# A change to a kernel

A Trainium2 kernel in Tile. Each change is traced through the code before it is run; then its result is given, and at the end why.

## The inputs

The reference program's inputs, by name, type and shape:

~~~text
x: float32 [6250, 128]
src: int32 [206250]
dst: int32 [206250]
edge_attr_48: float32 [206250, 48]
L0_gnn_w_self: float32 [128, 128]
L0_gnn_w_neigh: float32 [128, 128]
L0_gnn_b_neigh: float32 [128]
L1_gnn_Wl: float32 [128, 128]
L1_gnn_bl: float32 [128]
L1_gnn_Wr: float32 [128, 128]
L1_gnn_gn_weight: float32 [128]
L1_gnn_gn_bias: float32 [128]
L1_gnn_mean_scale: float32 [128]
L2_gnn_W: float32 [3, 128, 128]
L2_gnn_att_src: float32 [3, 4, 32]
L2_gnn_att_dst: float32 [3, 4, 32]
L2_gnn_bias: float32 [3, 128]
L3_gnn_u: float32 [64, 16]
L3_gnn_W1: float32 [288, 256]
L3_gnn_b1: float32 [256]
L3_gnn_W2: float32 [256, 128]
L3_gnn_b2: float32 [128]
~~~

## The kernel

This version passes the check below. Parts that the changes do not touch are left out, as marked.

~~~python
from contextlib import ExitStack
import numpy as np
import concourse.bass as bass
import concourse.tile as tile
from concourse import mybir
F32 = mybir.dt.float32
F16 = mybir.dt.float16
BF16 = mybir.dt.bfloat16
F8 = mybir.dt.float8e4
I32 = mybir.dt.int32
I8 = mybir.dt.int8
AF = mybir.ActivationFunctionType
OP = mybir.AluOpType
AX = mybir.AxisListType
PSUM = bass.MemoryType.PSUM
DRAM = bass.MemoryType.DRAM
N = 6250
E = 206250
D = 128
P = 128
NB = 49
NP = NB * P
LAST = N - (NB - 1) * P
NG = NP // 2
NT = 25
SR = 12891
BIGD = 8191
HS = 4096.0
EPS = 1e-5
CH = 512
NCH = 13
BT = 16
DE = 48
# ... lines 34 to 40 stand in the diff
NCHK = 32
RB = [(40, 9), (0, 8), (8, 8), (16, 8), (24, 8), (32, 8)]
LOS = 2048.0
AHEAD = 3.0
LATE = 6
ESR = 16.0
TR = 8192
BIG = 3.3e38
def widths(total, step):
    out = []
    o = 0
    while o < total:
        out.append((o, min(step, total - o)))
        o += step
    return out
class K:
    pass
class Load:
    def __init__(self):
        self.p = self.d = self.a = 0.0
    def step(self, p):
        self.p = max(self.p + p, self.d, self.a)
        self.d = max(self.d, self.p - AHEAD)
        self.a = max(self.a, self.p - AHEAD)
    def add(self, d=0.0, a=0.0):
        self.d += d
        self.a += a
    def pick(self, d, a):
        if self.a + a <= self.d + d:
            self.a += a
            return True
        self.d += d
        return False
def build(ctx, tc, a, out, dbg=None):
    nc = tc.nc
    k = K()
    k.nc, k.tc, k.a, k.out, k.dbg = nc, tc, a, out, dbg or {}
    k.const = ctx.enter_context(tc.tile_pool(name="const", bufs=1))
    k.dram = ctx.enter_context(tc.tile_pool(name="dram", bufs=1, space=DRAM))
    constants(k)
    nc_state(k)
    with ExitStack() as s:
        phase_a(k, s)
    with ExitStack() as s:
        gat(k, s)
    general(k)
    return k
def nc_state(k):
    c = k.const
    k.es = [c.tile([P, NH, NB], F32, name=f"es{i}") for i in range(2)]
    k.ed = [c.tile([P, NH, NB], F32, name=f"ed{i}") for i in range(2)]
    k.mh = [c.tile([P, NCHK, NH], F32, name=f"mh{i}") for i in range(2)]
    k.hd = [k.dram.tile([P, NH, NB, 33], F32, name=f"hd{i}") for i in range(3)]
    k.edr = [k.dram.tile([NH * NB, P], F32, name=f"edr{i}") for i in range(3)]
    k.he = k.dram.tile([2, P, NP], F32, name="he")
    k.x2d = k.dram.tile([P, NB, D], F32, name="x2d")
def constants(k):
    nc, c = k.nc, k.const
    k.identf = c.tile([P, P], F32, name="identf")
    with tc_pool(k, "cj", 1) as p:
        jp = p.tile([P, P], I32, name="jp")
        nc.gpsimd.iota(jp, pattern=[[1, P]], base=0, channel_multiplier=-1)
        nc.vector.tensor_scalar(k.identf, jp, 0.0, None, op0=OP.is_equal)
    k.ident16 = c.tile([P, P], F16, name="ident16")
    nc.vector.tensor_copy(k.ident16, k.identf)
    k.negid16 = c.tile([P, P], F16, name="negid16")
    nc.vector.tensor_scalar(k.negid16, k.identf, -1.0, None, op0=OP.mult)
    k.onesf = c.tile([P, P], F32, name="onesf")
    nc.gpsimd.memset(k.onesf, 1.0)
    k.mhalf = c.tile([P, 8], F32, name="mhalf")
    nc.gpsimd.memset(k.mhalf, -0.5)
    def weight(name, shape):
        t = c.tile(shape, F32, name="w_" + name)
        nc.sync.dma_start(t, k.a[name])
        return t
    def row(name, n):
        t = c.tile([P, n], F32, name="r_" + name)
        src = k.a[name]
        nc.sync.dma_start(t, bass.AP(tensor=src.tensor, offset=src.offset, ap=[[0, P], [1, n]]))
        return t
    k.w_self = weight("w_self", [P, P])
    k.w_neigh = weight("w_neigh", [P, P])
    k.wlT = weight("wlT", [P, P])
    k.wrT = weight("wrT", [P, P])
    k.b_neigh = row("b_neigh", P)
    k.bl = row("bl", P)
# ... lines 127 to 141 left out
    with ExitStack() as s:
        q = s.enter_context(tc_pool(k, "cq", 1))
        ps = s.enter_context(tc_pool(k, "cps", 1, space=PSUM))
# ... lines 145 to 148 left out
        up = ps.tile([P, 2], F32, name="up")
# ... lines 150 to 152 left out
        for i in range(3):
# ... lines 154 to 160 left out
            wp = ps.tile([P, 2 * NH], F32, name="wp")
# ... lines 162 to 182 left out
def phase_a(k, s):
    nc, tc, a = k.nc, k.tc, k.a
    k.keep = s.enter_context(tc.tile_pool(name="keep", bufs=1))
    keep = k.keep
    xx = k.xx = keep.tile([P, NB, D], F32, name="xx")
    h1 = k.h1 = keep.tile([P, NB, 2, D], F16, name="h1")
    base1 = k.base1 = keep.tile([P, NB, D], F32, name="base1")
    xv = a["x"].rearrange("(b p) f -> p b f", p=P)
    for o, w in widths(NB, 13):
        nc.sync.dma_start(xx[:, o:o + w, :], xv[:, o:o + w, :])
# ... lines 193 to 196 left out
    with ExitStack() as sa:
        wa = sa.enter_context(tc.tile_pool(name="wa", bufs=1))
        h0 = wa.tile([P, NB, 2, D], F16, name="h0")
# ... lines 200 to 205 left out
        with ExitStack() as sp:
            prep_l0(k, sp, h0)
        build_a(k, sa, keysT, h0)
    with ExitStack() as sb:
        phase_b(k, sb)
def prep_edges(k, s, keysT):
# ... lines 212 to 214 left out
    ps = s.enter_context(tc.tile_pool(name="peps", bufs=2, space=PSUM))
# ... lines 216 to 228 left out
    cps = ps.tile([P, NT, 9], F32, name="cps")
# ... lines 230 to 252 left out
    for o, w in widths(NT, 5):
        win = q2.tile([P, 5, 2, P], I32, name="win")
        for i in range(w):
            nc.gpsimd.indirect_dma_start(
                out=win[:, i, :, :].rearrange("p a b -> p (a b)"), out_offset=None, in_=a["windows"],
                in_offset=bass.IndirectOffsetOnAxis(ap=r0i[:, o + i:o + i + 1], axis=0))
        sh = [P, w, P]
        dl = q2.tile([P, 5, P], F32, name="dl")[:, :w]
        nc.vector.tensor_tensor(dl, win[:, :w, 0, :], g2[:, o:o + w, None].to_broadcast(sh), op=OP.subtract)
        for j in range(3):
            lj = q2.tile([P, 5, P], F16, name="lj")[:, :w]
            nc.vector.tensor_scalar(lj, dl, float(j), None, op0=OP.is_lt)
            nc.vector.tensor_reduce(cn[:, o:o + w, j], lj, axis=AX.X, op=OP.add)
        nc.vector.tensor_scalar(dl, dl, -1.0, 2.0, op0=OP.max, op1=OP.min)
        inv = q2.tile([P, 5, P], F32, name="inv")[:, :w]
        nc.vector.scalar_tensor_tensor(inv, dl, -1.0, dl, op0=OP.add, op1=OP.mult)
        nc.vector.scalar_tensor_tensor(dl, inv, 128.0, dl, op0=OP.mult, op1=OP.add)
        si = q2.tile([P, 5, P], I32, name="si")[:, :w]
        nc.vector.tensor_scalar(si, win[:, :w, 1, :], 7, None, op0=OP.logical_shift_right)
        rk = q2.tile([P, 5, P], F16, name="rk")[:, :w]
        nc.vector.scalar_tensor_tensor(rk, si, 2.0, dl, op0=OP.mult, op1=OP.add)
        si2 = q2.tile([P, 5, P], I32, name="si2")[:, :w]
        nc.vector.tensor_scalar(si2, win[:, :w, 1, :], 127, None, op0=OP.bitwise_and)
        sp = q2.tile([P, 5, P], F16, name="sp")[:, :w]
        nc.vector.tensor_copy(sp, si2)
        for i in range(w):
            tp = ps.tile([P, 2, P], F16, name="tp")
            nc.tensor.transpose(tp[:, 0, :], rk[:, i, :], k.ident16)
            nc.tensor.transpose(tp[:, 1, :], sp[:, i, :], k.ident16)
            nc.scalar.copy(keysT[:, o + i, :, :], tp)
    st = q.tile([P, 2, 2, NT], F32, name="st")
    for j in range(2):
        nc.vector.tensor_tensor(st[:, j, 0, :], cn[:, :, j + 1], cn[:, :, j], op=OP.subtract)
        nc.vector.scalar_tensor_tensor(st[:, j, 1, :], r0, 16.0, cn[:, :, j + 1], op0=OP.mult, op1=OP.add)
    jq = q.tile([P, 64, 2], F32, name="jq")
    nc.gpsimd.iota(jq, pattern=[[-1, 64], [0, 2]], base=0, channel_multiplier=1, allow_small_or_imprecise_dtypes=True)
    sel = q.tile([P, 2, 2, P], F32, name="sel")
    nc.gpsimd.memset(sel, 0.0)
    for u in range(2):
        for j in range(2):
            nc.vector.tensor_scalar(sel[:, u, j, :].rearrange("p (q j) -> p q j", j=2)[:, :, j:j + 1],
                                    jq[:, :, j:j + 1], float(64 * u), None, op0=OP.is_equal)
    nd = ps.tile([P, 2, 2, NT], F32, name="nd")
    for u in range(2):
        for j in range(2):
            nc.tensor.matmul(nd[:, u, :, :], sel[:, u, j, :], st[:, j, :, :], start=(u == 0 and j == 0), stop=(j == 1),
                             skip_group_check=True)
    deg = k.const.tile([P, 50], F32, name="deg")
    end = k.const.tile([P, 50], F32, name="end")
    for u in range(2):
        nc.vector.tensor_copy(deg.rearrange("p (t u) -> p t u", u=2)[:, :, u], nd[:, u, 0, :])
        nc.vector.tensor_copy(end.rearrange("p (t u) -> p t u", u=2)[:, :, u], nd[:, u, 1, :])
    k.deg, k.end = deg, end
    nc.vector.tensor_scalar(k.rdeg, deg[:, :NB], 1.0, None, op0=OP.max)
    nc.vector.reciprocal(k.rdeg, k.rdeg)
    k.rdegs = k.const.tile([P, NB], F32, name="rdegs")
    nc.vector.tensor_scalar(k.rdegs, k.rdeg, 1.0 / HS, None, op0=OP.mult)
    bad = k.bad = k.const.tile([P, 8], F32, name="bad")
    nc.vector.memset(bad, 0.0)
    f1 = q.tile([P, NT], F32, name="f1")
    f2 = q.tile([P, NT], F32, name="f2")
    nc.vector.tensor_scalar(f1, cn[:, :, 2], 127.5, None, op0=OP.is_gt)
    nc.vector.tensor_scalar(f2, cn[:, :, 0], 0.5, None, op0=OP.is_lt)
    nc.vector.scalar_tensor_tensor(f2, r0, 0.5, f2, op0=OP.is_gt, op1=OP.mult)
    nc.vector.tensor_tensor(f1, f1, f2, op=OP.max)
    nc.vector.memset(f1[64:, NT - 1:], 0.0)
    nc.vector.tensor_reduce(bad[:, 0:1], f1, axis=AX.X, op=OP.max)
    f3 = q.tile([P, 50], F32, name="f3")
    nc.vector.tensor_scalar(f3, deg, float(HALO), None, op0=OP.is_gt)
    nc.vector.tensor_reduce(bad[:, 6:7], f3, axis=AX.X, op=OP.max)
def split(k, pool, hs, hl, n):
    nc = k.nc
    nc.scalar.copy(hl[:, :, 0, :], hs)
    nc.vector.tensor_tensor(hl[:, :, 1, :], hs, hl[:, :, 0, :], op=OP.subtract)
def prep_l0(k, s, h0):
    nc, tc = k.nc, k.tc
    q = s.enter_context(tc.tile_pool(name="pl", bufs=2))
    ps = s.enter_context(tc.tile_pool(name="plps", bufs=2, space=PSUM))
    for o, w in widths(NB, 4):
        hs = q.tile([P, 4, D], F32, name="hs")
        def write(b, rs, nb):
# ... lines 334 to 350 stand in the diff
        nc.gpsimd.tensor_tensor(add, add, bias[:, None, :].to_broadcast([P, w, P]), op=OP.add)
        nc.vector.tensor_tensor(dst, mp[:, :w, :], add, op=OP.add)
def aggregate(k, ag, a_t, h, o, b0, w):
    nc = k.nc
    cols = slice(b0 * P, (b0 + w) * P)
    for sb in range(NB):
        for i in range(2):
            nc.tensor.matmul(ag[:, cols], h[:, sb, i, :], a_t[:, sb, cols], start=(sb == 0 and i == 0), stop=False,
                             skip_group_check=True)
            if (2 * sb + i) * w % 4 == 0:
                yield
    for b in range(b0, b0 + w):
        for i in range(2):
            nc.tensor.matmul(ag[:, b * P:(b + 1) * P], h[:, o + b, i, :], k.negid16, start=False,
                             stop=(b == b0 + w - 1 and i == 1), skip_group_check=True)
    yield
class Work:
    def __init__(self):
        self.q = []
    def add(self, steps):
        self.q.append(steps)
    def run(self, n=None):
        while self.q and n != 0:
            if next(self.q[0], self) is self:
                self.q.pop(0)
            else:
                n = None if n is None else n - 1
def run(steps, n=None):
    while steps is not None and n != 0:
        if next(steps, steps) is steps:
            return
        n = None if n is None else n - 1
def build_a(k, s, keysT, h0):
    nc, tc = k.nc, k.tc
    c1 = s.enter_context(tc.tile_pool(name="ba1", bufs=1, side="right"))
    ap = s.enter_context(tc.tile_pool(name="baA", bufs=2))
    oh = s.enter_context(tc.tile_pool(name="baO", bufs=2, side="right"))
    q = s.enter_context(tc.tile_pool(name="baQ", bufs=1))
    pm = s.enter_context(tc.tile_pool(name="baM", bufs=2, space=PSUM))
    pg = s.enter_context(tc.tile_pool(name="baG", bufs=2, space=PSUM))
    pp = s.enter_context(tc.tile_pool(name="baP", bufs=1, space=PSUM))
    io = c1.tile([P, P, BT], F16, name="io")
    nc.gpsimd.iota(io, pattern=[[1, P], [0, BT]], base=0, channel_multiplier=0, allow_small_or_imprecise_dtypes=True)
    def onehots(c, at, wb, work, each, ready=None):
        for u in range(wb * 4):
            t, g0 = divmod(c * 256 + u * BT, P)
            L = oh.tile([P, P, BT], F16, name="L")
            R = oh.tile([P, 98, BT], F16, name="R")
            nc.vector.tensor_tensor(R, io[:, :98, :], keysT[:, t, 0, None, g0:g0 + BT].to_broadcast([P, 98, BT]),
                                    op=OP.is_equal)
            nc.vector.tensor_tensor(L, io, keysT[:, t, 1, None, g0:g0 + BT].to_broadcast([P, P, BT]),
                                    op=OP.is_equal)
            for v in range(2):
                M = pm.tile([P, 8, P], F32, name="M")
                for g in range(8):
                    nc.tensor.matmul(M[:, g, :98], L[:, :, v * 8 + g], R[:, :, v * 8 + g], start=True, stop=True,
                                     skip_group_check=True)
                col = u * 32 + v * 16
                nc.scalar.activation(at[:, :, col:col + 16].rearrange("p s (g j) -> p s g j", j=2),
                                     M[:, :, :98].rearrange("p g (s j) -> p s g j", j=2), AF.Copy, saturate=True)
                work.run(each)
            if u % 4 == 3:
                b = u // 4
                blk = at[:, 4 * c + b, b * P:(b + 1) * P]
                nc.vector.tensor_tensor(blk, blk, k.ident16, op=OP.add, saturate=False)
                if ready:
                    ready(b)
        r, h = (c // 2, c % 2) if c < 12 else (5, 2)
        nc.sync.dma_start(k.adram[r][:, :, h * CH:h * CH + wb * P].rearrange("s p w -> p s w"), at[:, :, :wb * P])
        if "A" in k.dbg:
            nc.sync.dma_start(k.dbg["A"][:, :, c * CH:c * CH + wb * P].rearrange("s p w -> p s w"), at[:, :, :wb * P])
# ... lines 422 to 427 stand in the diff
        yield
        for b in range(wb):
            nc.vector.scalar_tensor_tensor(k.xx[:, o + b, :], mp[:, b, :], k.rdegs[:, o + b:o + b + 1],
                                           k.xx[:, o + b, :], op0=OP.mult, op1=OP.add)
        yield
        hs = q.tile([P, 4, D], F32, name="hs")
        def write(b, rs, nb):
            nc.scalar.activation(hs[:, b, :], k.xx[:, o + b, :], AF.Relu, bias=nb, scale=rs)
        layer_norm(k, q, k.xx[:, o:o + wb, :], wb, HS, write)
        if "x1" in k.dbg:
            nc.sync.dma_start(k.dbg["x1"][:, o:o + wb, :], k.xx[:, o:o + wb, :])
# ... lines 439 to 445 stand in the diff
    order = [NCH - 1] + list(range(NCH - 1))
# ... lines 447 to 462 stand in the diff
    nc, a = k.nc, k.a
    q1 = s.enter_context(tc_pool(k, "es1", 1, side="right"))
    q3 = s.enter_context(tc_pool(k, "es3", 3, side="right"))
    q2 = s.enter_context(tc_pool(k, "es2", 2, side="right"))
    k.esum = k.dram.tile([P, EP, DE], F32, name="esum")
    k.emax = k.dram.tile([P, EP, DE], F32, name="emax")
    pieces = [(o - HALO, w) for o, w in widths(HALO + EP, PIECE)]
    assert pieces[1][0] == 0
    W = PIECE + 1
    fs = q1.tile([P, len(pieces), W], BF16, name="fs")
    fx = q1.tile([P, len(pieces), W], BF16, name="fx")
    src = a["edge_attr"]
    def load(i):
        o, n = pieces[i]
        mx = q3.tile([P, W, DE], F32, name="mx")
        nc.gpsimd.dma_start(mx[:, 1:n + 1, :].rearrange("p n f -> p (n f)"),
                            bass.AP(tensor=src.tensor, offset=src.offset + (o + HALO) * DE,
                                    ap=[[EP * DE, P], [1, n * DE]]))
        return mx
    def flags():
        n1 = HALO + EP + 1
        seq = q2.tile([P, W, DE], F32, name="sm").rearrange("p n f -> p (n f)")[:, :n1].bitcast(I32)
        nc.sync.dma_start(seq, a["dseq"])
        lt = q2.tile([P, W, DE], F32, name="sm").rearrange("p n f -> p (n f)")[:, :n1 - 1]
        nc.vector.tensor_tensor(lt, seq[:, 1:], seq[:, :-1], op=OP.is_lt)
        nc.vector.tensor_reduce(k.bad[:, 1:2], lt, axis=AX.X, op=OP.max)
        nc.vector.memset(fs, 0.0)
        m = (len(pieces) - 1) * PIECE
        nc.vector.tensor_tensor(fs[:, :len(pieces) - 1, 1:], seq[:, 1:m + 1].rearrange("p (i n) -> p i n", n=PIECE),
                                seq[:, :m].rearrange("p (i n) -> p i n", n=PIECE), op=OP.is_equal)
        n = pieces[-1][1]
        nc.vector.tensor_tensor(fs[:, len(pieces) - 1, 1:n + 1], seq[:, m + 1:m + n + 1], seq[:, m:m + n], op=OP.is_equal)
        nc.vector.tensor_scalar(fx, fs, 2.0, -1.0, op0=OP.mult, op1=OP.add)
        nc.vector.tensor_scalar(fx, fx, BIG, None, op0=OP.mult)
    nxt = load(0)
    flags()
    yield
    psm = pmx = None
    for i, (o, n) in enumerate(pieces):
        mx = nxt
        if i + 1 < len(pieces):
            nxt = load(i + 1)
        sm = q2.tile([P, W, DE], F32, name="sm")
        for t, prev, c0, f, op0, op1 in ((sm, psm, 0.0, fs, OP.mult, OP.add), (mx, pmx, -BIG, fx, OP.min, OP.max)):
            if prev is None:
                nc.vector.memset(mx[:, 0, :], c0)
            else:
                nc.vector.tensor_copy(mx[:, 0, :], prev)
            for c in range(DE):
                nc.vector.tensor_tensor_scan(t[:, :n + 1, c], f[:, i, :n + 1], mx[:, :n + 1, c], c0, op0=op0, op1=op1)
                if c % 4 == 3:
                    yield
            if o >= 0:
                nc.gpsimd.dma_start((k.esum if t is sm else k.emax)[:, o:o + n, :], t[:, 1:n + 1, :])
        psm, pmx = sm[:, n, :], mx[:, n, :]
        yield
def tc_pool(k, name, bufs, **kw):
    return k.tc.tile_pool(name=name, bufs=bufs, **kw)
def phase_b(k, s):
    pp = s.enter_context(tc_pool(k, "bP", 2, space=PSUM))
    p1 = s.enter_context(tc_pool(k, "bS", 1, space=PSUM))
    sums = p1.tile([P, 4, P], F32, name="sums")
    sqs = p1.tile([P, 4, P], F32, name="sqs")
    qs = s.enter_context(tc_pool(k, "bsh", 1))
    k.shift = qs.tile([P, P], F32, name="shift")
    scans = edge_scans(k, s)
    run(scans, 1)
    with ExitStack() as s1:
        second_layer(k, s1, pp, sums, sqs, scans)
    q = s.enter_context(tc_pool(k, "bN", 2))
    q1 = s.enter_context(tc_pool(k, "bN1", 1))
    pg = s.enter_context(tc_pool(k, "bNP", 4, space=PSUM))
    graph_norm(k, q1, q, pg, sums, sqs, scans)
    run(scans)
def second_layer(k, s, pp, sums, sqs, scans):
    nc = k.nc
    ap = s.enter_context(tc_pool(k, "bA", 6))
    q = s.enter_context(tc_pool(k, "bQ", 2))
    pg = s.enter_context(tc_pool(k, "bG", 2, space=PSUM))
    q1 = s.enter_context(tc_pool(k, "bQ1", 1))
# ... lines 543 to 545 left out
    f = k.base1
    for c in range(NCH):
        wb = min(4, NB - 4 * c)
        o = 4 * c
        r, h = (c // 2, c % 2) if c < 12 else (5, 2)
        ag = pg.tile([P, CH], F32, name="ag")
        for t in range(7):
            at = ap.tile([P, 7, CH], F8, name="at")
            nc.sync.dma_start(at[:, :, :wb * P],
                              k.adram[r][7 * t:7 * t + 7, :, h * CH:h * CH + wb * P].rearrange("s p w -> p s w"))
            junk = q1.tile([P, 7, CH], F8, name="junk")
            nc.scalar.activation(junk[:, :, :wb * P], at[:, :, :wb * P], AF.Relu, bias=m8,
                                 accum_out=over[:, c * 7 + t:c * 7 + t + 1], saturate=False)
            for i in range(7):
                for v in range(2):
                    nc.tensor.matmul(ag[:, :wb * P], k.h1[:, 7 * t + i, v, :], at[:, i, :wb * P],
                                     start=(t == 0 and i == 0 and v == 0), stop=False, skip_group_check=True)
            run(scans, 4)
        for b in range(wb):
            for v in range(2):
                nc.tensor.matmul(ag[:, b * P:(b + 1) * P], k.h1[:, o + b, v, :], k.negid16, start=False,
                                 stop=(b == wb - 1 and v == 1), skip_group_check=True)
        agT = q.tile([P, CH], F32, name="agT")
        nc.scalar.copy(agT[:, :wb * P], ag[:, :wb * P])
        mp = pp.tile([P, 4, P], F32, name="mps")
        for b in range(wb):
            nc.tensor.matmul(mp[:, b, :], agT[:, b * P:(b + 1) * P], k.wlT, start=True, stop=True)
        for b in range(wb):
            nc.vector.scalar_tensor_tensor(f[:, o + b, :], mp[:, b, :], k.rdegs[:, o + b:o + b + 1], f[:, o + b, :],
                                           op0=OP.mult, op1=OP.add)
        nc.scalar.activation(f[:, o:o + wb, :], f[:, o:o + wb, :], AF.Gelu)
        fv = f[:, o:o + wb, :]
        if c == 0:
            m0 = pp.tile([P, 4, P], F32, name="mps")
            nc.tensor.matmul(m0, k.onesf, fv, start=True, stop=True)
            nc.vector.tensor_reduce(k.shift, m0.rearrange("p b f -> p f b"), axis=AX.X, op=OP.add)
            nc.vector.scalar_tensor_tensor(k.shift, k.shift, 1.0 / CH, k.mean_scale, op0=OP.mult, op1=OP.mult)
        df = q.tile([P, 4, P], F32, name="df")
        nc.gpsimd.tensor_tensor(df[:, :wb, :], fv, k.shift[:, None, :].to_broadcast([P, wb, P]), op=OP.subtract)
        nc.scalar.activation(df[:, :wb, :], df[:, :wb, :], AF.Square)
        for acc, t in ((sums, fv), (sqs, df[:, :wb, :])):
            if wb == 4:
# ... lines 588 to 592 left out
def graph_norm(k, q1, q, pp, sums, sqs, scans):
    nc = k.nc
    f = k.base1
# ... lines 596 to 620 left out
    def one(o, w):
        bc = [P, w, P]
        x = k.xx[:, o:o + w, :]
# ... lines 624 to 636 left out
    def three(o, w, chunk):
        nc.vector.scalar_tensor_tensor(nb[:, o:o + w], mv[:, o:o + w, 0], -1.0, rs[:, o:o + w], op0=OP.mult, op1=OP.mult)
        hs = q.tile([P, 3, D], F32, name="hs2")
        for b in range(w):
            nc.scalar.activation(hs[:, b, :], k.xx[:, o + b, :], AF.Relu, bias=nb[:, o + b:o + b + 1],
                                 scale=rs[:, o + b:o + b + 1])
        return project(k, q, pp, hs, o, w, 0, chunk)
    ch = widths(NB, 3)
    live = []
    for i in range(len(ch) + 7):
# ... lines 647 to 650 left out
        for steps in live:
            run(steps, 1)
        if 0 <= i - 3 < len(ch):
            live.append(three(*ch[i - 3], i - 3))
            run(live[-1], 1)
        live = live[-4:]
        run(scans, 2)
    if "x2" in k.dbg:
        nc.sync.dma_start(k.dbg["x2"], k.xx)
# ... lines 660 to 664 left out
def project(k, q, ps, hs, o, w, layer, chunk):
    nc = k.nc
    tp = ps.tile([P, 4, P], F32, name="mps")
    hT = q.tile([P, 3, P], F32, name="phT")
    for b in range(w):
        nc.tensor.transpose(tp[:, b, :], hs[:, b, :], k.identf)
# ... lines 671 to 675 left out
    mp = ps.tile([P, 4, P], F32, name="mps").rearrange("p a b -> p (a b)")[:, :3 * HW].rearrange(
# ... lines 677 to 694 left out
def gat(k, s):
# ... lines 696 to 702 left out
    pools.ps = s.enter_context(tc_pool(k, "gps", 8, space=PSUM))
# ... lines 704 to 707 left out
def layer_terms(k, pools, layer):
# ... lines 709 to 719 left out
    t1 = pools.ps.tile([P, 4, P], F32, name="mps")
# ... lines 721 to 750 left out
    for u in range(2):
        t2 = pools.ps.tile([P, 4, P], F32, name="mps")
# ... lines 753 to 780 left out
def gat_layer(k, pools, layer):
# ... lines 782 to 784 left out
    with ExitStack() as s:
# ... lines 786 to 793 left out
        for r, (b0, nb) in enumerate(RB):
            first, last = r == 0, r == len(RB) - 1
            W = nb * P
            ad = k.adram[b0 // 8]
            A = []
            for t in range(7):
                at = pools.A.tile([P, 7, 9 * P], F8, name="at")
# ... lines 801 to 808 left out
            else:
                tf = leaky_part(k, pools, A, X, T, nb)
                units, over = nb * NB + 2 * LATE + 1, (NH - 1) * NB - 8 if last else NH * NB
            every = 8 if layer < 2 else 7
            for h in range(NH):
                if last and h == NH - 1:
                    run(side)
                    run(tf)
                    side = combine(k, q, layer, v, b0, nb, U, T, o, 0, h)
# ... lines 818 to 823 left out
                nc.gpsimd.dma_start(eb, er[h * NB + b0:h * NB + b0 + nb, :].rearrange("b p -> (b p)")[None, :]
                                    .to_broadcast([P, W]))
                hp = [bank(pools) for _ in range(3)]
                for sb in range(NB):
# ... lines 828 to 851 left out
                    if lag <= n0 < over:
                        run(tf, units * (n0 + 1) // over - units * n0 // over)
                    with k.tc.issue_after(masked.ins):
                        if n0 % every == every - 1 and not done:
                            run(side, 1)
                        if not first and n0 % 4 == 3:
                            run(extra, 1)
                done = (U, hp, h, nb)
            run(tf)
            run(side)
            if last:
                evacuate(k, *done)
                run(combine(k, q, layer, v, b0, nb, U, T, o, NH - 1, NH))
                side = None
            else:
                side = combine(k, q, layer, v, b0, nb, U, T, o, 0, NH)
            if layer < 2:
                after = forward(k, q2, pools.ps, o, b0, nb, layer + 1)
            else:
                after = mlp(k, pools, q3, q, o, b0, nb)
            side = (x for g in (side, after) if g for x in g)
        run(side)
        run(extra)
# ... lines 875 to 883 left out
def bank(pools):
    return pools.ps.tile([P, 4, P], F32, name="mps").rearrange("p a b -> p (a b)")
def forward(k, q, ps, o, b0, nb, layer):
    for x, w in widths(nb, 3):
        yield from project(k, q, ps, o[:, x:x + w, :], b0 + x, w, layer, k.chunk)
        k.chunk += 1
def leaky_head(k, pools, A, X, T, nb, h):
    nc = k.nc
    tp = [bank(pools) for _ in range(2)]
# ... lines 893 to 899 left out
    for _ in range(LATE):
# ... lines 901 to 908 left out
def leaky_part(k, pools, A, X, T, nb):
    nc = k.nc
    def finish(b, tp):
        pv = tp.rearrange("p h (l c) -> p h l c", l=2)
        nc.scalar.mul(T[:, b, :, :], pv[:, :, 1, :], 1.0 / LOS)
        nc.vector.tensor_tensor(T[:, b, :, :], T[:, b, :, :], pv[:, :, 0, :], op=OP.add)
        k.load.add(0.25, 0.3)
    prev = None
    for b in range(nb):
        tp = bank(pools)[:, :264].rearrange("p (h c) -> p h c", h=NH)
        for sb in range(NB):
# ... lines 920 to 922 left out
            if sb == 2 * LATE and prev:
                finish(*prev)
            yield
        prev = b, tp
    for _ in range(2 * LATE):
        yield
    finish(*prev)
    yield
def combine(k, q, layer, v, b0, nb, U, T, o, h0, h1):
    nc = k.nc
    n = h1 - h0
    cost = 0.06 + n * nb * 0.034
    UE, UF = U[:, :nb, h0:h1, 0, :], U[:, :nb, h0:h1, 1, :]
    sh = [P, nb, n, 33]
    def tgt(e):
        return e[:, h0:h1, b0:b0 + nb].rearrange("p h b -> p b h")[:, :, :, None].to_broadcast(sh)
    nc.vector.tensor_tensor(UF, UF, T[:, :nb, h0:h1], op=OP.subtract)
# ... lines 940 to 952 left out
    nc.vector.tensor_tensor(rd, rd, v.hx[:, None, h0:h1].to_broadcast([P, nb, n]), op=OP.mult)
    ov = o[:, :, h0 * HC:h1 * HC]
# ... lines 955 to 958 left out
    nc.vector.tensor_tensor(ov, ov, k.gbias[layer][:, None, h0 * HC:h1 * HC].to_broadcast([P, nb, n * HC]), op=OP.add)
# ... lines 960 to 970 left out
    if f"go{layer}" in k.dbg and h1 == NH:
        nc.sync.dma_start(k.dbg[f"go{layer}"][:, b0:b0 + nb, :], o)
    k.load.add(cost)
    yield
def edge_part(k, s, pools):
# ... lines 976 to 986 left out
    for o, w in widths(NB, 4):
        f1 = q1.tile([96, 4, P], F32, name="f1")
        f2 = q1.tile([48, 4, P], F32, name="f2")
        for b in range(w):
# ... lines 991 to 998 left out
            tp = pools.ps.tile([P, 4, P], F32, name="mps")
# ... lines 1000 to 1005 left out
        for m in range(2):
            hp = pools.ps.tile([P, 4, P], F32, name="mps")
# ... lines 1008 to 1014 left out
def mlp(k, pools, q, q1, ov, b0, nb):
    nc = k.nc
    x2 = q1.tile([P, 9, P], F32, name="e")[:, :nb]
    nc.sync.dma_start(x2, k.x2d[:, b0:b0 + nb, :])
    nc.gpsimd.tensor_tensor(ov, ov, x2, op=OP.add)
    yield
    for o, w in widths(nb, 4):
        x3 = ov[:, o:o + w, :]
        hs = q.tile([P, 4, P], F32, name="h3")
        def write(b, rs, nb_):
            nc.scalar.activation(hs[:, b, :], x3[:, b, :], AF.Relu, bias=nb_, scale=rs)
# ... lines 1026 to 1028 left out
        tp = pools.ps.tile([P, 4, P], F32, name="mps")
        for b in range(w):
            nc.tensor.transpose(tp[:, b, :], hs[:, b, :], k.identf)
# ... lines 1032 to 1034 left out
        nc.gpsimd.tensor_tensor(x3, x3, hs[:, :w, :], op=OP.add)
# ... lines 1036 to 1040 left out
        nc.sync.dma_start(hid[:, :, :w, :].rearrange("p m b n -> p m (b n)"),
                          k.he[:, :, (b0 + o) * P:(b0 + o + w) * P].rearrange("m p n -> p m n"))
        hp = [pools.ps.tile([P, 4, P], F32, name="mps") for _ in range(2)]
# ... lines 1044 to 1051 left out
        op = pools.ps.tile([P, 4, P], F32, name="mps")
# ... lines 1053 to 1060 left out
        lo = b0 + o
# ... lines 1062 to 1067 left out
def general(k):
    nc, tc = k.nc, k.tc
    with ExitStack() as s:
        q = s.enter_context(tc_pool(k, "fl", 1))
        ps = s.enter_context(tc_pool(k, "flp", 1, space=PSUM))
        b1 = q.tile([P, 1], F32, name="b1")
        nc.vector.tensor_reduce(b1, k.bad, axis=AX.X, op=OP.max)
        tp = ps.tile([1, P], F32, name="tp")
# ... lines 1076 to 1085 left out
class General:
    def __init__(self, k, s):
# ... lines 1088 to 1090 left out
        self.ps = s.enter_context(tc_pool(k, "geP", 1, space=PSUM))
# ... lines 1092 to 1118 left out
    def turn(self, x, w=P):
        tp = self.ps.tile([P, P], F32, name="gtp")
# ... lines 1121 to 1130 left out
    def edges(self, body):
        nc, k = self.nc, self.k
        win = k.a["windows"].rearrange("r (s p) -> r s p", s=2)
        with self.tc.For_i(0, EP, 1) as i:
# ... lines 1135 to 1139 left out
            tp = self.ps.tile([P, P], F32, name="gtp")
# ... lines 1141 to 1152 left out
    def add_rows(self, name, di, S, v):
        w = self.t[name].shape[1]
        cp = self.ps.tile([P, HW], F32, name="cp")
# ... lines 1156 to 1159 left out
    def max_cols(self, S, v, w):
# ... lines 1161 to 1164 left out
        for f in range(w):
            tp = self.ps.tile([P, P], F32, name="gtp")
# ... lines 1167 to 1183 left out
    def two(self, h, wh, g, wg, bias):
        nc = self.nc
        mp = self.ps.tile([P, P], F32, name="gmp")
# ... lines 1187 to 1193 left out
    def col_sum(self, acc, t, at):
# ... lines 1195 to 1197 left out
        mp = self.ps.tile([P, P], F32, name="gmp")
        nc.tensor.matmul(mp, self.k.onesf, t, start=True, stop=True)
        nc.vector.tensor_tensor(acc, acc, mp, op=OP.add)
    def heads(self, at, x, layer):
        nc = self.nc
        xT = self.turn(x)
        mp = self.ps.tile([P, HW], F32, name="cp")
# ... lines 1205 to 1229 left out
    def go(self):
# ... lines 1231 to 1240 left out
        def first(at):
            x = self.load(at(a["x"]), D, "x")
            g, _ = self.neighbours(at)
            y = self.two(self.norm(x, "h"), k.w_self, g[:, :D], k.w_neigh, k.b_neigh)
# ... lines 1245 to 1249 left out
        def second(at):
            h = self.load(at(t["h"]), 132, "h")
            g, _ = self.neighbours(at)
            f = self.two(h[:, :D], k.wrT, g[:, :D], k.wlT, k.bl)
# ... lines 1254 to 1296 left out
        self.blocks(self.last)
        nc.sync.dma_start(k.out, t["o"][:N, :])
    def attention(self, layer):
# ... lines 1300 to 1318 left out
        def finish(at):
            s = self.load(at(t["s"]), 132, "s").rearrange("p (h c) -> p h c", c=33)
            r = q.tile([P, NH], F32, name="rs")
            nc.vector.reciprocal(r, s[:, :, HC])
            o = q.tile([P, D], F32, name="go")
            nc.vector.tensor_tensor(o.rearrange("p (h c) -> p h c", c=HC), s[:, :, :HC],
                                    r[:, :, None].to_broadcast([P, NH, HC]), op=OP.mult)
            nc.vector.tensor_tensor(o, o, self.k.gbias[layer], op=OP.add)
            e = q.tile([P, D], F32, name="ge")
            nc.vector.tensor_scalar(e, o, 0.0, None, op0=OP.min)
            nc.scalar.activation(e, e, AF.Exp)
            nc.vector.tensor_scalar(o, o, 0.0, -1.0, op0=OP.max, op1=OP.add)
            nc.vector.tensor_tensor(o, o, e, op=OP.add)
            if layer < 2:
                self.heads(at, o, layer + 1)
            else:
                x = self.load(at(t["x"]), D, "x")
                nc.vector.tensor_tensor(x, x, o, op=OP.add)
                nc.sync.dma_start(at(t["x"]), x)
        self.blocks(finish)
    def last(self, at):
# ... lines 1340 to 1355 left out
        op = self.ps.tile([P, P], F32, name="gop")
        for m in range(2):
            hp = self.ps.tile([P, P], F32, name="gmp")
# ... lines 1359 to 1369 left out
def layout(i):
# ... lines 1371 to 1381 left out
    r["w_self"] = f["L0_gnn_w_self"]
    r["w_neigh"] = f["L0_gnn_w_neigh"]
    r["b_neigh"] = f["L0_gnn_b_neigh"]
    r["wlT"] = f["L1_gnn_Wl"].T
    r["wrT"] = f["L1_gnn_Wr"].T
    r["bl"] = f["L1_gnn_bl"]
# ... lines 1388 to 1393 left out
        at = np.zeros((NH, HC, 2, NH), np.float32)
# ... lines 1395 to 1410 left out
def kernel(**inputs):
    import concourse.bacc as bacc
    from concourse.bass_utils import run_bass_kernel_spmd
# ... lines 1414 to 1424 left out
~~~

## The check

Each version is built for the chip and then run in the instruction-level simulator with its race detector on. The run must end, and the outputs must be finite and agree with the reference within bounds. A version can fail by a data race, a semaphore race, a deadlock, NaN or inf, wrong values, a read of memory that it has not written, or a refusal by the build. The simulator fills memory that was never written with NaN and refuses most reads of bytes that still belong to an earlier tile. Tile gives a tile its slot at its first write; tiles of one tag take their slots in the order in which the code first writes them, while other ready work may be reordered; a deadlock over slots is found when the kernel is built.

## Change 1, to the kernel above

~~~diff
--- before.py
+++ after.py
@@ -34,7 +34,7 @@
 EP = 1612
 PIECE = 72
 HALO = 72
-SPLIT = 3
+SPLIT = 1
 NH = 4
 HC = 32
 HW = 136
@@ -334,17 +334,20 @@
             nc.scalar.activation(hs[:, b, :], k.xx[:, o + b, :], AF.Relu, bias=nb, scale=rs)
         layer_norm(k, q, k.xx[:, o:o + w, :], w, HS, write)
         split(k, q, hs[:, :w, :], h0[:, o:o + w, :, :], w)
-        self_term(k, q, ps, hs, w, k.w_self, k.b_neigh, k.xx[:, o:o + w, :], k.xx[:, o:o + w, :])
+        run(self_term(k, q, ps, hs, w, k.w_self, k.b_neigh, k.xx[:, o:o + w, :], k.xx[:, o:o + w, :]))
 def self_term(k, q, ps, hs, w, wt, bias, add, dst):
     nc = k.nc
     tp = ps.tile([P, 4, P], F32, name="tps")
     for b in range(w):
         nc.tensor.transpose(tp[:, b, :], hs[:, b, :], k.identf)
+    yield
     hT = q.tile([P, 4, P], F32, name="hT")
     nc.scalar.mul(hT[:, :w, :], tp[:, :w, :], 1.0 / HS)
+    yield
     mp = ps.tile([P, 4, P], F32, name="mps")
     for b in range(w):
         nc.tensor.matmul(mp[:, b, :], hT[:, b, :], wt, start=True, stop=True)
+    yield
     if add is None:
         nc.vector.tensor_tensor(dst, mp[:, :w, :], bias[:, None, :].to_broadcast([P, w, P]), op=OP.add)
     else:
@@ -422,6 +425,7 @@
     def finish(o, ag, wb):
         agT = q.tile([P, CH], F32, name="agT")
         nc.scalar.copy(agT[:, :wb * P], ag[:, :wb * P])
+        yield
         mp = pp.tile([P, 4, P], F32, name="mps")
         for b in range(wb):
             nc.tensor.matmul(mp[:, b, :], agT[:, b * P:(b + 1) * P], k.w_neigh, start=True, stop=True)
@@ -439,7 +443,7 @@
         yield
         split(k, q, hs[:, :wb, :], k.h1[:, o:o + wb, :, :], wb)
         yield
-        self_term(k, q, pp, hs, wb, k.wrT, k.bl, None, k.base1[:, o:o + wb, :])
+        yield from self_term(k, q, pp, hs, wb, k.wrT, k.bl, None, k.base1[:, o:o + wb, :])
         nc.vector.scalar_tensor_tensor(k.xx[:, o:o + wb, :], hs[:, :wb, :], 1.0 / HS, k.xx[:, o:o + wb, :],
                                        op0=OP.mult, op1=OP.add)
     work = Work()
@@ -447,16 +451,19 @@
     for n, c in enumerate(order):
         wb = min(4, NB - 4 * c)
         at = ap.tile([P, NB, CH], F8, name="at")
-        ag = [pg.tile([P, CH], F32, name="ag") for _ in range(2)]
         last = n >= NCH - SPLIT
-        groups = [(0, 3), (3, 1)] if last else [(0, 2), (2, 2)] if wb == 4 else [(0, 1)]
+        ag = [pg.tile([P, CH], F32, name="ag") for _ in range(2 if last else 1)]
         def ready(b):
-            for g, (o, w) in enumerate(groups):
-                if o <= b < o + w and (last or b == o + w - 1):
-                    b0, bw = (b, 1) if last else (o, w)
-                    work.add(aggregate(k, ag[g], at, h0, 4 * c, b0, bw))
-                    if b == o + w - 1:
-                        work.add(finish(4 * c + o, ag[g][:, o * P:], w))
+            if last:
+                work.add(aggregate(k, ag[b // 3], at, h0, 4 * c, b, 1))
+                if b >= 2:
+                    o, w = (0, 3) if b == 2 else (3, 1)
+                    work.add(finish(4 * c + o, ag[b // 3][:, o * P:], w))
+            elif b % 2 or wb == 1:
+                w = min(wb, 2)
+                work.add(aggregate(k, ag[0], at, h0, 4 * c, b + 1 - w, w))
+                if b == wb - 1:
+                    work.add(finish(4 * c, ag[0], wb))
         onehots(c, at, wb, work, 4, ready)
     work.run()
 def edge_scans(k, s):
~~~

### Trace

1. The diff, in order.
 - `SPLIT` goes from 3 to 1. It is used in `last = n >= NCH - SPLIT`.
 - `prep_l0` wraps `self_term(...)` in `run(...)`. It touches tags `tps`, `hT` and `mps`.
 - `self_term` gains three `yield`s, so it becomes a generator. Its tiles are unchanged.
 - `finish` gains a `yield` after the `agT` copy and calls `yield from self_term(...)`. It touches pools `baQ` (bufs=1) and `baP` (bufs=1, PSUM).
 - The chunk loop takes one `ag` bank per ordinary chunk and two for a `last` one. `groups` is gone, and `ready` picks the aggregates and the finish directly, now with `wb` up to 4.

2. Does any printed call to `self_term` now create a generator and drop it? There are two printed calls. `prep_l0` uses `run(steps)` with n=None. Its loop goes on until `next(steps, steps) is steps`, and `n = None if n is None else n - 1` keeps n at None. All code after the third yield is therefore traced, including `nc.gpsimd.tensor_tensor(add, ...)` and the add into `dst`. `finish` uses `yield from`, which also runs the tail before the `scalar_tensor_tensor` on `k.xx`. `run` is a module-level function, resolved at call time, and neither caller shadows it. The yielded value is None, never the generator, so neither `run` nor `Work.run` stops early.

3. `SPLIT = 1`: `last` holds for n >= 12, that is n=12 only. `order` is [12, 0, ..., 11], so n=12 is c=11 with wb=4. c=12 (n=0) has wb = min(4, 49-48) = 1 and is not last.

4. `ready` by hand.
 - n=0, c=12, wb=1: `onehots` has u=0..3 and b=0. `b % 2 or wb == 1` is true, w=1, and `aggregate(..., 48, 0, 1)` is added. b == wb-1 gives `finish(48, ag[0], 1)`.
 - Middle trip, c=5, wb=4: b=0 adds nothing. b=1 gives w=2 and b0=1+1-2=0. b=2 adds nothing. b=3 gives b0=2, w=2, then `finish(20, ag[0], 4)`.
 - Last trip, c=11: b=0,1,2 use ag[0], since b//3 is 0, at columns 0, 128 and 256. b=2 adds `finish(44, ag[0][:, 0:], 3)`. b=3 uses ag[1] at columns 384:512 and adds `finish(47, ag[1][:, 384:], 1)`.
 Together the finishes cover blocks 0..48 once each, so `h1`, `base1` and `xx` are complete for `phase_b`. Arguments of `aggregate` and `finish` are bound when the generator is created, so the later rebinding of `ag`, `at` and `c` does not reach queued work.

5. Two accumulation groups now share one bank in an ordinary chunk. Does the second `start=(sb == 0 and i == 0)` harm the first? The Trainium skill's PSUM page says that such a matmul clears the written bits of the whole 2 KiB bank on the written quadrants, but not the data. Harm needs the first group still to be adding. `Work.run` only advances `self.q[0]` and pops it when exhausted, so columns 0:256 receive all 98 matmuls plus their four `negid16` matmuls before the first matmul on 256:512. TensorE matmuls start and complete in program order on that skill's account. But the scheduler may reorder ready work: could it put the second group's start earlier? Both groups write one tile on the same engine, with bank-level dependency tracking and queue order, so the traced order holds. Columns 0:256 keep their data with clear bits, and nothing adds there again. Columns 256:512 are set by the second group's first matmul before its `start=False` ones, the correction included. This place is sound.

6. In the last chunk ag[0] takes three starts at columns 0, 128 and 256, one after the other in the queue. The same argument applies. ag[1] has a single group.

7. Is `at` complete when read? Block b of `at` ends with u=4b+3. `ready(b)` is called after both `activation` writes of that u and after the `blk` addition. The aggregate on 0:256 is added at u=7, the one on 256:512 at u=15. Single-block ones come at u=3, 7, 11 and 15. Every column read has been written for all 49 sb.

8. Can lagging work meet a recycled `at` slot (bufs=2)? The steps decide it. An aggregate with w=2 yields when (2sb+i)*2 % 4 == 0, i=0 only: 49, plus 1, makes 50. With w=1 it yields at even sb: 25, plus 1, makes 26. `finish` now has five of its own yields and three of `self_term`, 8 in all. A full chunk offers 16*2*4 = 128 steps. Chunk n leaves 50+8 = 58 for chunk n+1, which has used 64 steps when u=7 ends. Its own first aggregate then takes 50 of the remaining 64. Nothing of chunk n is left when `at` of n+2 is first written. n=0 leaves 26+8 = 34, also gone. In n=12: 58 old steps, 26 and 26 make 110, then part of b=2 (added after 96), and `work.run()` drains the rest.

9. `ag` slots (bufs=2): the order of first writes is chunk n's bank, then that of n+1 only after `finish(n)` is through. At the end there are three names: n=11's, ag[0] and ag[1]. ag[1] is written after the readers of n=11's bank and of ag[0] have been traced. No first write waits on a later-traced reader, so no cycle forms.

10. Could the new yields let two users of a bufs=1 tag interleave? `agT` is written, then a yield, then its matmuls. `tps`, `hT`, `mps` and `hs` also live across yields. Between yields `onehots` touches none of these tags, and only one `Work` item is active. `finish`'s `mps` is read by its `scalar_tensor_tensor` before `self_term` writes the next `mps`. `hs` is read by the final `xx` update before any new `finish`. The reuse is serial.

11. Shapes at wb=4: `agT` [P,512] from one bank, `mps` [P,4,P] = 2048 B, one bank, `hs` and `hT` with four blocks. All are declared at that size. PSUM: `M` 2 banks x2, `ag` 2, `mps` 1, `tps` 1, eight in total as before. `layer_norm` is not printed, but `prep_l0` calls it with w=4. Any scratch growth in `baQ` from three blocks to four would be small, and the total cannot be formed from the printed lines. Operands keep their engines: ScalarE and VectorE read PSUM, GpSimd only SBUF.

12. Values: `rdegs[:, o + b]` with o=4c and b=0..3 matches the mp block. The correction uses `h[:, o + b]` with o=4c and b from b0, again the right block.

13. Weighing: no fault was met. The riskiest new access is `finish` reading 512 columns of one bank filled by two groups that each start. It is closed by `Work.run` advancing only `self.q[0]`, together with the start clearing bits and not data. What remains is the unprinted `layer_norm` and the space total. The version is expected to pass.

Verdict before the run: it passes the check (chance of passing: 94 in 100).

### Result

The version passed the check.

## Why change 1 passed

A near version read memory that it had not written, or went out of bounds:

~~~text
RuntimeError: Attempt to read data for sbuf tensor h1_174 (id: 46) accessed memory that's uninitialized
~~~

From that version to this one (the hunks that bear on the fault; 4 others are left out):

~~~diff
--- before.py
+++ after.py
@@ -35,5 +35,5 @@
 PIECE = 72
 HALO = 72
-SPLIT = 13
+SPLIT = 1
 NH = 4
 HC = 32
@@ -448,14 +452,17 @@
         wb = min(4, NB - 4 * c)
         at = ap.tile([P, NB, CH], F8, name="at")
-        ag = [pg.tile([P, CH], F32, name="ag") for _ in range(2)]
         last = n >= NCH - SPLIT
-        groups = [(0, 3), (3, 1)] if last else [(0, 2), (2, 2)] if wb == 4 else [(0, 1)]
+        ag = [pg.tile([P, CH], F32, name="ag") for _ in range(2 if last else 1)]
         def ready(b):
-            for g, (o, w) in enumerate(groups):
-                if o <= b < o + w and (last or b == o + w - 1):
-                    b0, bw = (b, 1) if last else (o, w)
-                    work.add(aggregate(k, ag[g], at, h0, 4 * c, b0, bw))
-                    if b == o + w - 1:
-                        work.add(finish(4 * c + o, ag[g][:, o * P:], w))
+            if last:
+                work.add(aggregate(k, ag[b // 3], at, h0, 4 * c, b, 1))
+                if b >= 2:
+                    o, w = (0, 3) if b == 2 else (3, 1)
+                    work.add(finish(4 * c + o, ag[b // 3][:, o * P:], w))
+            elif b % 2 or wb == 1:
+                w = min(wb, 2)
+                work.add(aggregate(k, ag[0], at, h0, 4 * c, b + 1 - w, w))
+                if b == wb - 1:
+                    work.add(finish(4 * c, ag[0], wb))
         onehots(c, at, wb, work, 4, ready)
     work.run()
~~~

The easiest break was block 48. Chunk c=12 is n=0 in `order`, has wb=1, and `ready` fires for b=0 only. With SPLIT = 1, `last` holds for n=12 alone. Here `elif b % 2 or wb == 1` is true, w is 1, and `if b == wb - 1` queues `finish(48, ag[0], 1)`, whose `split` writes `k.h1[:, 48]`.

The near version set SPLIT = 13, so `last` was true at n=0 and the groups were `(0, 3), (3, 1)`. Its finish needed `b == o + w - 1`, that is b=2, which a one-block chunk never reaches. `h1` block 48 stayed unwritten while `second_layer` reads `k.h1[:, 7 * t + i, v, :]` up to block 48. That fits the message on `h1_174`. The message names the tensor but not the block; the code singles out 48. The new `last` branch also needs `b >= 2`, so the small SPLIT still keeps chunk 12 out of it.

The deciding rule is from the code: each block needs one `finish` before `phase_b`. The shared `ag` bank is sound too: `Work.run` drives only `self.q[0]`, and the PSUM page says a starting matmul clears bits, not data.

On a chip. No chip run of this version is shown, and a pass in the simulator leaves that open.

The trace in hindsight. The forecast was right. Step 4 decided it: it ran n=0 by hand, found `finish(48, ag[0], 1)`, and counted blocks 0..48 once each. One reason in step 5 needs care: bank-level tracking adds no wait between two TensorE accesses to one bank. They keep queue order only, and its conclusion rests on the order in which `Work.run` emits the groups. The recounts hold: 50 and 26 steps per aggregate, 8 per finish, 128 per full chunk, 58 and 34 left over, 110 before b=2 in the last chunk, eight PSUM banks. Step 11 left the scratch of the unprinted `layer_norm` open; the pass settles that it fits and that four blocks give right values. Step 13 named the shared bank as the riskiest access, though the near failure lay in the coverage that step 4 had closed.

To carry over. When a change moves which chunks take a special split, run the short chunk through it and check that the condition which queues its finishing work can be met by the block indices it really produces.
